# Cross-attention, then a shared gated and routed-expert feed-forward, with layer norms

A Trainium2 kernel in raw Bass, and a series of changes to it. Each change is traced through the code, then its result is given.

The kernel gives each engine its own instruction stream, and most engines walk one common list, `steps`, taking the branches that concern them. Projection jobs use four PSUM banks in turn. K and Q results are split into three bf16 parts through `TMP` and `parts`, stored to DRAM, and loaded back by `sp` into the stacked slots `QS` and `KS`. Score units, row maxima, attention sums, the second layer norm, the router and the expert products then follow, with maxima and most later products passing through a two-deep ring of PSUM bank pairs. Counted semaphores alone order the engines and DMA queues: `kq_hi`, `kq_mid` and `kq_split` carry the splits, `stk_loaded` the slots, and `ring_full` and `ring_empty` the ring.

## The inputs

The reference program's inputs, by name, type and shape:

~~~text
x: float32 [2, 512, 256]
ctx_1024: float32 [2, 1024, 256]
L0_xattn_W_Q: float32 [256, 256]
L0_xattn_b_Q: float32 [256]
L0_xattn_W_K: float32 [256, 256]
L0_xattn_b_K: float32 [256]
L0_xattn_W_V: float32 [256, 256]
L0_xattn_b_V: float32 [256]
L0_xattn_W_O: float32 [256, 256]
L0_xattn_b_O: float32 [256]
L0_ffn_router_w: float32 [8, 256]
L0_ffn_router_bias: float32 [8]
L0_ffn_sw1: float32 [256, 512]
L0_ffn_sw3: float32 [256, 512]
L0_ffn_sw2: float32 [512, 256]
L0_ffn_ew1: float32 [8, 256, 256]
L0_ffn_ew2: float32 [8, 256, 256]
~~~

## The kernel

This version passes the check below. Parts that the changes do not touch are left out, as marked.

~~~python
from contextlib import ExitStack
import concourse.bass as bass
from concourse import mybir
F32 = mybir.dt.float32
F32R = mybir.dt.float32r
BF16 = mybir.dt.bfloat16
ALU = mybir.AluOpType
ACT = mybir.ActivationFunctionType
AX = mybir.AxisListType
P = 128
B, S, T, D = 2, 512, 1024, 256
NH, DK = 16, 16
NE, HS = 8, 512
N = 512
KT = D // P
GH = 4
NG = B * NH // GH
HG = NH // GH
QT = S // P
KP = T // P // 2
UG = GH * KP
NU = NG * UG
LEAD = 22
TERMS = 6
KROWS = TERMS * DK
EPS = 1e-5
BF16_ONES = 1.0 + 2.0 ** -9 - 2.0 ** -16
SLOTS = 3
PR = 8
HR = 7
EW = 6
def xattn_ffn(nc, x, ctxT, wqT, wkT, wvT, woP, smalls, bias_rows, sw1, sw3, sw2, ew1, ew2, out):
    splits = [("w", 0), ("c", 0, 0), ("c", 0, 1), ("w", 1), ("w", 2), ("c", 1, 0), ("c", 1, 1)]
    jobs = [("T", 0, 0, 0), ("T", 0, 1, 0), ("K", 0, 0, 0), ("K", 0, 0, 1), ("Q", 0, 0, 0),
            ("K", 0, 1, 0), ("K", 0, 1, 1), ("Q", 0, 1, 0)] + [("V", 0, i, 0) for i in range(4)]
    jobs += [("T", 1, 0, 0), ("T", 1, 1, 0)]
    for m in range(2):
        jobs += [("K", 1, m, 0), ("K", 1, m, 1), ("Q", 1, m, 0)]
    jobs += [("V", 1, i, 0) for i in range(4)] + [("B", 0, 0, 0)]
    NJ = len(jobs)
    POOL_MID = 9
    kq_jobs = [j for j in jobs if j[0] in "KQ"]
    kq_of = {j: c for c, j in enumerate(kq_jobs)}
    def job_frees(i, upto):
        return sum(1 for n in range(upto) if n % 4 == i)
    def around_unit(n):
        todo = []
        m = n + LEAD
        if m < NU:
            todo += [("max", m)]
        g1 = (m - UG - 2) // UG
        if (m - UG - 2) % UG == 0 and 0 < g1 < NG:
            todo += [("negmax", g1)]
# ... lines 54 to 58 left out
        if 0 <= g < NG:
            if r == 3:
                todo += [("evac", g)]
            if r == 5:
                todo += [("recip", g)]
            if g < NG - 1:
                if r == 9:
                    todo += [("sums", g)]
                if r == 11:
                    todo += [("norm", g)]
                if r == 14 and g % HG == HG - 1:
                    todo += [("oproj", g // HG)]
        if n == 6 * UG + 1:
            todo += [("stats2", 0)]
        if n == 6 * UG + 4:
            todo += [("rstd2", 0)]
        if n == 6 * UG + 6:
            todo += [("norm2", 0)]
        if n == 6 * UG + 9:
            todo += [("xpose2", 0)]
        if n == 6 * UG + 13:
            todo += [("router", 0)]
        return todo
    steps = [("stats", 0), ("split", 0), ("rstd", 0), ("split", 1), ("norm1", 0), ("split", 2), ("split", 3)]
    steps += [("job", 0), ("job", 1), ("job", 2), ("mid", 0), ("mid", 1), ("split", 4), ("job", 3), ("mid", 2), ("job", 4)]
    steps += [("stats", 1), ("mid", 3), ("rstd", 1), ("job", 5), ("mid", 4), ("norm1", 1), ("job", 6)]
    steps += [("mid", 5), ("ones", 0), ("job", 7), ("split", 5), ("mid", 6), ("split", 6), ("mid", 7), ("ones", 1)]
    m = 0
    for n in range(8, NJ):
        steps.append(("job", n))
        if n == 13:
            steps.append(("wo",))
        if m < UG and n >= 11:
            steps.append(("max", m))
            m += 1
        if n > 8:
            steps.append(("mid", n - 1))
    steps += [("mid", NJ - 1), ("clear",), ("ones", 2)] + [("max", i) for i in range(m, UG)]
    steps += [("negmax", 0)] + [("max", m) for m in range(UG, LEAD)]
    for n in range(NU + 6):
        if n < NU:
            steps.append(("unit", n))
        steps += around_unit(n)
    pairs = [(tb, k) for tb in range(2) for k in range(4 + NE)]
    steps += [("h", 0), ("h", 1), ("sums", NG - 1), ("norm", NG - 1), ("h", 2), ("h", 3), ("oproj", 1)]
    for p in range(4, len(pairs)):
        tb, k = pairs[p]
        if p == 6:
            steps += [("stats2", 1), ("rstd2", 1), ("norm2", 1)]
        steps.append(("h", p))
        if p == 8:
            steps += [("xpose2", 1)]
        if p == 9:
            steps += [("router", 1)]
        if k == 4:
            steps.append(("y", tb * (NE + 1)))
        elif k > 4:
            steps.append(("y", tb * (NE + 1) + k - 4))
        elif k == 0:
            steps.append(("y", tb * (NE + 1) - 1))
    steps.append(("y", 2 * (NE + 1) - 1))
# ... lines 120 to 123 left out
    def y_of_entry(i):
        tb, k = i // (4 + 2 * NE), i % (4 + 2 * NE)
        return tb * (NE + 1) + (0 if k < 4 else 1 + (k - 4) // 2)
    def entry_of_pair(p):
        tb, k = pairs[p]
        return tb * (4 + 2 * NE) + (k if k < 4 else 4 + 2 * (k - 4))
    NSW = 6
    NCH = NSW + 2 * 2 * NE
    sw_src = [sw1[0:P, :], sw1[P:D, :], sw3[0:P, :], sw3[P:D, :],
              sw2[0:2 * P, :].rearrange("(k p) n -> p k n", p=P), sw2[2 * P:, :].rearrange("(k p) n -> p k n", p=P)]
    EARLY = NSW + EW
    def chunk_src(c):
        if c < NSW:
            return sw_src[c]
        q = (c - NSW) // 2 % NE
        return (ew1, ew2)[(c - NSW) % 2][q].rearrange("(k p) n -> p k n", p=P)
    with ExitStack() as ctx:
        def sb(name, shape, dt):
            return ctx.enter_context(nc.sbuf_tensor(name, shape, dt))
        def sem(name):
            return ctx.enter_context(nc.semaphore(name))
        psum = ctx.enter_context(nc.psum_tensor("psum", [P, 8, N], F32))
# ... lines 146 to 149 left out
        SWH = sb("SWH", [P, NSW, 1024], F32R)
        WH = sb("WH", [P, 10, N], F32R)
        XT = sb("XT", [P, 8, N], F32R)
        PB = sb("PB", [P, PR, 2 * N], F32)
        VA = sb("VA", [P, B, 8, NH, DK + 1], F32)
        QS = [sb(f"QS{i}", [P, GH, S], BF16) for i in range(SLOTS)]
        KS = [sb(f"KS{i}", [P, GH, T], BF16) for i in range(SLOTS)]
        RAW = sb("RAW", [P, 2, N], F32)
        TMP = sb("TMP", [P, 4, N], F32)
        PARTS = sb("PARTS", [P, 2, 3, N], BF16)
# ... lines 160 to 192 left out
        WK, WQ, WV = 0, 1, 2
# ... lines 194 to 196 left out
        U, RC, RU = TMP[:, 0, :], TMP[:, 1, :], TMP[:, 3, :]
# ... lines 198 to 203 left out
        qs_d = nc.dram_tensor("qs_d", (B, 2, 3, 2, DK, GH, S), BF16, kind="Internal").ap()
        ks_d = nc.dram_tensor("ks_d", (B, 2, 3, 2, DK, GH, T), BF16, kind="Internal").ap()
# ... lines 206 to 216 left out
        std_ready = sem("std_ready")
        dve_chain = sem("dve_chain")
        xn_ready = sem("xn_ready")
        split_hi = sem("split_hi")
        w_lo = sem("w_lo")
        ctx_lo = sem("ctx_lo")
        pool_split = sem("pool_split")
        pool_chain = sem("pool_chain")
        jobs_done = sem("jobs_done")
        job_free = [sem(f"job_free{i}") for i in range(4)]
        xt_hi = sem("xt_hi")
        kq_hi = sem("kq_hi")
        kq_rest = sem("kq_rest")
        kq_mid = sem("kq_mid")
        kq_split = sem("kq_split")
        kq_stored = [sem(f"kq_stored{c}") for c in range(len(kq_jobs))]
        stk_loaded = [sem(f"stk_loaded{i}") for i in range(SLOTS)]
        bias_loaded = [sem(f"bias_loaded{i}") for i in range(2)]
        ring_full = sem("ring_full")
        ring_empty = sem("ring_empty")
        negm_ready = sem("negm_ready")
        scores_done = sem("scores_done")
        exp_done = sem("exp_done")
        pv_done = sem("pv_done")
        u_ready = sem("u_ready")
# ... lines 242 to 259 left out
        def ring_bank(st, i=0):
            return bank[4 + 2 * (ring_at[st] % 2) + i]
        def kq_count(b, m):
            return 3 * (2 * b + m)
        @block.sync
        def _(sp):
            cT = ctxT.rearrange("(k p) t -> p k t", p=P)
            xt = x.rearrange("(t p) d -> p t d", p=P)
            sp.dma_start(x_sb[:, 0:4, :], xt[:, 0:4, :]).then_inc(ld_x[0], 16)
            sp.dma_start(wraw[:, WK], wkT.rearrange("(k p) n -> p k n", p=P)).then_inc(ld_w[WK], 16)
            for tb in range(2):
                sp.dma_start(craw[:, :, tb * N:(tb + 1) * N], cT[:, :, tb * N:(tb + 1) * N]).then_inc(ld_ctx[tb], 16)
            sp.dma_start(wraw[:, WQ], wqT.rearrange("(k p) n -> p k n", p=P)).then_inc(ld_w[WQ], 16)
            sp.dma_start(small[:, :], smalls).then_inc(ld_small, 16)
            sp.dma_start(x_sb[:, 4:8, :], xt[:, 4:8, :]).then_inc(ld_x[1], 16)
            sp.dma_start(wraw[:, WV], wvT.rearrange("(k p) n -> p k n", p=P)).then_inc(ld_w[WV], 16)
            sp.dma_start(craw[:, :, T:], cT[:, :, T:]).then_inc(ld_ctx[2], 16)
            sp.dma_start(woraw, woP).then_inc(ld_wo, 16)
            sp.dma_start(rows[:, :], bias_rows.rearrange("(a n) -> a n", a=1).broadcast_to([P, D + NE]))\
              .then_inc(ld_rows, 16)
            def load_stack(g):
                b, hg, s = g // HG, g % HG, g % SLOTS
                if hg % 2 == 0:
                    for c in range(kq_count(b, hg // 2), kq_count(b, hg // 2) + 3):
                        sp.wait_ge(kq_stored[c], 16)
                if g == 2:
                    sp.wait_ge(jobs_done, jobs.index(("T", 1, 1, 0)) + 1)
                if g >= SLOTS:
                    sp.wait_ge(scores_done, 2 * UG * (g - SLOTS + 1))
                row = 0
                for n in (3, 2, 1):
                    rows = slice(row, row + n * DK)
                    sp.dma_start(QS[s][rows, :, :].rearrange("r j t -> r (j t)"),
                                 qs_d[b, hg // 2, 3 - n:4 - n, hg % 2].rearrange("o d j t -> o d (j t)")
                                 .broadcast_to([n, DK, GH * S])).then_inc(stk_loaded[s], 16)
                    sp.dma_start(KS[s][rows, :, :].rearrange("r j t -> r (j t)"),
                                 ks_d[b, hg // 2, 0:n, hg % 2].rearrange("p d j t -> p d (j t)"))\
                        .then_inc(stk_loaded[s], 16)
                    row += n * DK
            def load_bias(g):
                sp.wait_ge(ring_empty, ring_at[("negmax", g)] + 1)
                for c in range(2):
                    sp.dma_start(QS[g % SLOTS][KROWS + c:KROWS + c + 1, :, :],
                                 nrow[GH * c:GH * c + GH, g % 2, :]).then_inc(bias_loaded[g % 2], 16)
            def load_chunk(c):
                if c == 0:
                    sp.wait_ge(kq_stored[11], 16)
                if c >= 2:
                    sp.wait_ge(w_split, c - 1)
                dst = RAW[:, c % 2, :]
                if c >= 4:
                    dst = dst.rearrange("p (k n) -> p k n", k=2)
                sp.dma_start(dst, chunk_src(c)).then_inc(wraw_loaded[c % 2], 16)
            for c, (kind, b, m, tb) in enumerate(kq_jobs):
                sp.wait_ge(kq_split, c + 1)
                dst = qs_d[b, m] if kind == "Q" else ks_d[b, m, :, :, :, :, tb * N:(tb + 1) * N]
                sp.dma_start(dst.rearrange("p l d j t -> (l d j) p t"), parts[c % 3])\
                    .then_inc(kq_stored[c], 16)
                if c == 2:
                    load_stack(0)
                if c == 4:
                    load_stack(1)
                if c == 8:
                    load_stack(2)
            load_bias(0)
            for g in range(NG):
                if g + 1 < NG:
                    load_bias(g + 1)
                if g + SLOTS < NG:
                    load_stack(g + SLOTS)
                sp.wait_ge(u_ready, g + 1)
                sp.dma_start(sums16[:, :], U[DK::32, :]).then_inc(su_loaded, 16)
                sp.wait_ge(su_recip, g + 1)
                sp.dma_start(RU[DK::32, :], rsum16[:, :]).then_inc(ru_loaded, 16)
                for c in range(2 * g, min(2 * g + 2, EARLY)):
                    load_chunk(c)
            for c in range(EARLY, NCH):
                load_chunk(c)
            for tb in range(2):
                sp.wait_ge(ring_empty, ring_at[("y", (tb + 1) * (NE + 1) - 1)] + 1)
                sp.dma_start(out.rearrange("(t p) d -> p t d", p=P)[:, 4 * tb:4 * tb + 4, :],
                             x_sb[:, 4 * tb:4 * tb + 4, :]).then_inc(stored, 16)
            sp.wait_ge(stored, 32)
        @block.gpsimd
        def _(pool):
# ... lines 345 to 354 left out
            pool.memset(RU, 0.0).then_inc(ru_zero, 1)
            pool.memset(VA[:, :, :, :, DK:DK + 1], 1.0).then_inc(consts, 1)
            for e in range(NE):
                pool.memset(desc[:, e:e + 1], float(NE - e)).then_inc(consts, 1)
            thirds = 0
            for st in steps:
                if st[0] == "split" and splits[st[1]][0] == "c":
                    _, b, tb = splits[st[1]]
                    c0 = b * T + tb * N
                    pool.wait_ge(split_hi, st[1] + 1)
                    pool.tensor_tensor(ctx_hl[1][:, :, c0:c0 + N], craw[:, :, c0:c0 + N],
                                       raw(ctx_hl[0][:, :, c0:c0 + N]), ALU.subtract).then_inc(ctx_lo, 1)
                    lows = 2 * b + tb + 1
                elif st[0] == "mid" and jobs[st[1]][0] in "KQ":
                    n = st[1]
                    c = kq_of[jobs[n]]
                    if c >= POOL_MID:
                        pool.wait_ge(kq_hi, c + 1)
                        pool.wait_ge(job_free[n % 4], n // 4 + 1)
                        pool.tensor_tensor(TMP[:, c % 3, :], TMP[:, c % 3, :], parts[c % 3][:, 0, :], ALU.subtract)\
                            .then_inc(kq_rest, 1)
                        pool.wait_ge(kq_rest, c - POOL_MID + 1)
                        pool.tensor_scalar(parts[c % 3][:, 1, :], TMP[:, c % 3, :], 1.0, 1.0, ALU.mult, ALU.mult)\
                            .then_inc(kq_mid, 1)
                    pool.wait_ge(kq_mid, c + 1)
                    pool.tensor_tensor(parts[c % 3][:, 2, :], TMP[:, c % 3, :], parts[c % 3][:, 1, :], ALU.subtract)\
                        .then_inc(kq_split, 1)
                    thirds += 1
                elif st[0] == "ones":
                    pool.wait_ge(consts, 3 + 1 + NE)
                    pool.wait_ge(kq_split, thirds)
                    pool.wait_ge(ctx_lo, lows)
                    if st[1] == 2:
                        pool.wait_ge(pool_split, 2)
                        pool.wait_ge(jobs_done, jobs.index(("T", 1, 1, 0)) + 1)
                    pool.memset(KS[st[1]][KROWS:KROWS + 2, :, :].bitcast(F32), BF16_ONES).then_inc(ones, 1)
                    pool.wait_ge(ones, st[1] + 1)
                elif st[0] == "wo":
                    pool.wait_ge(ld_small, 16)
                    pool.tensor_scalar(rw[:, 0], rw_raw, 1.0, 1.0, ALU.mult, ALU.mult).then_inc(pool_chain, 1)
                    pool.wait_ge(ld_wo, 16)
                    pool.tensor_scalar(wo_hl[0], woraw, 1.0, 1.0, ALU.mult, ALU.mult).then_inc(pool_chain, 1)
                    pool.wait_ge(pool_chain, 2)
                    pool.tensor_tensor(rw[:, 1], rw_raw, raw(rw[:, 0]), ALU.subtract).then_inc(pool_split, 1)
                    pool.tensor_tensor(wo_hl[1], woraw, raw(wo_hl[0]), ALU.subtract).then_inc(pool_split, 1)
            pool.wait_ge(xn_ready, 8)
            pool.wait_ge(job_free[(NJ - 1) % 4], job_frees((NJ - 1) % 4, NJ))
            for t in range(8):
                pool.tensor_tensor(x_sb[:, t, :], x_sb[:, t, :], bo_sb[:, :], ALU.add).then_inc(bo_added, 1)
            def split_chunk(c):
# ... lines 405 to 407 left out
                else:
                    s = (c - NSW) % EW
                    hi, lo = R1[:, s, 0:N], R1[:, s, N:]
                    if c == NSW:
                        pool.wait_ge(jobs_done, NJ)
                    if c >= EARLY:
                        q = (c - EARLY) // 2
                        pool.wait_ge(ring_full, ring_at[("y", q // NE * (NE + 1) + 1 + q % NE)] + 1)
                pool.tensor_scalar(hi, RAW[:, c % 2, :], 1.0, 1.0, ALU.mult, ALU.mult).then_inc(pool_chain, 1)
                pool.wait_ge(pool_chain, 3 + c)
                pool.tensor_tensor(lo, RAW[:, c % 2, :], raw(hi), ALU.subtract).then_inc(w_split, 1)
            for g in range(NG):
                for c in range(2 * g, min(2 * g + 2, EARLY)):
                    split_chunk(c)
                pool.wait_ge(a_hi, g + 1)
                pool.tensor_tensor(ao[g % HG][1], RC, raw(ao[g % HG][0]), ALU.subtract).then_inc(a_lo, 1)
            for c in range(EARLY, NCH):
                split_chunk(c)
        @block.scalar
        def _(act):
            def deviation(n, ts):
                act.wait_ge(var_ready, n)
                act.activation(std[:, ts], ve[:, ts], ACT.Sqrt).then_inc(std_ready, 1)
            def split_high(i):
                it = splits[i]
                if it[0] == "w":
                    act.wait_ge(ld_w[it[1]], 16)
                    act.activation(w_hl[it[1]][0], wraw[:, it[1]], ACT.Copy).then_inc(split_hi, 1)
                else:
                    act.wait_ge(ld_ctx[it[2] if it[1] == 0 else 2], 16)
                    c0 = it[1] * T + it[2] * N
                    act.activation(ctx_hl[0][:, :, c0:c0 + N], craw[:, :, c0:c0 + N], ACT.Copy).then_inc(split_hi, 1)
            def job(n):
                kind, b, m, tb = jobs[n]
                if kind == "T":
                    act.wait_ge(jobs_done, n + 1)
                    act.activation(xt_hl[0][:, m, b, :], bank[n % 4][:, :], ACT.Copy).then_inc(xt_hi, 1)
                if kind == "V":
                    act.wait_ge(jobs_done, n + 1)
                    act.activation(VA[:, b, 2 * m:2 * m + 2, :, 0:DK],
                                   bank[n % 4].rearrange("p (t h d) -> p t h d", t=2, h=NH), ACT.Copy)\
                       .then_inc(job_free[n % 4], 1)
                if kind in "KQ":
                    c = kq_of[jobs[n]]
                    act.wait_ge(jobs_done, n + 1)
                    if c == 0:
                        act.wait_ge(ld_small, 16)
                    if c >= 3:
                        act.wait_ge(kq_split, c - 2)
                        act.wait_ge(kq_stored[c - 3], 16)
                    bias = bqk[:, m:m + 1] if kind == "Q" else bqk[:, 2 + m:3 + m]
                    act.activation(TMP[:, c % 3, :], bank[n % 4][:, :], ACT.Identity, bias=bias).then_inc(kq_hi, 1)
                    act.activation(parts[c % 3][:, 0, :], bank[n % 4][:, :], ACT.Identity, bias=bias)\
                        .then_inc(job_free[n % 4], 1)
            def unit(n):
                if n >= PR:
                    act.wait_ge(pv_done, 2 * (n // 4) - 2)
                elif n == 0:
                    act.wait_ge(pool_split, 2)
                    act.wait_ge(w_lo, 3)
                    act.wait_ge(ctx_lo, 4)
                for i in range(2):
                    act.wait_ge(scores_done, 2 * n + i + 1)
                    act.activation(PB[:, n % PR, i * N:(i + 1) * N], bank[(2 * n + i) % 3], ACT.Exp,
                                   scale=DK ** -0.5).then_inc(exp_done, 1)
            def hidden(p):
                tb, k = pairs[p]
                act.wait_ge(h_full, p + 1)
                if p == 0:
                    act.wait_ge(pv_done, 2 * (NU // 4 - 1))
                for i in range(1 if k < 4 else 2):
                    e = entry_of_pair(p) + i
                    if e >= 4:
                        act.wait_ge(ht_ready, e - 3)
                    act.activation(PB[:, e % 4, N:], bank[2 * (p % 2) + i], ACT.Silu if k < 4 else ACT.Gelu)\
                       .then_inc(g_ready, 1)
            for st in steps:
                if st[0] == "split":
                    split_high(st[1])
                elif st[0] == "job":
                    job(st[1])
                elif st[0] in ("rstd", "rstd2"):
                    deviation(st[1] + (1 if st[0] == "rstd" else 3), slice(4 * st[1], 4 * st[1] + 4))
                elif st[0] == "unit":
                    unit(st[1])
                elif st[0] == "evac":
                    g = st[1]
                    act.wait_ge(pv_done, 2 * (g + 1) * KP)
                    if g:
                        act.wait_ge(ring_empty, ring_at[("sums", g - 1)] + 1)
                    else:
                        act.wait_ge(kq_split, len(kq_jobs))
                        act.wait_ge(acc_zero, 1)
                    act.activation(U, acc, ACT.Copy).then_inc(u_ready, 1)
                elif st[0] == "norm":
                    g = st[1]
                    act.wait_ge(ring_empty, ring_at[("sums", g)] + 1)
                    if g == 0:
                        act.wait_ge(jobs_done, NJ)
                    if g == HG:
                        act.wait_ge(ring_full, ring_at[("oproj", 0)] + 1)
                    act.activation(ao[g % HG][0], RC, ACT.Copy).then_inc(a_hi, 1)
                elif st[0] == "xpose2":
                    b = st[1]
                    act.wait_ge(ring_full, ring_at[st] + 1)
                    for i in range(2):
                        act.activation(xt_hl[0][:, i, b, :], ring_bank(st, i), ACT.Copy).then_inc(t2_hi, 1)
# ... lines 515 to 522 left out
        def _(dve):
            chain = [0]
            def link(ins):
                chain[0] += 1
                ins.then_inc(dve_chain, 1)
                dve.wait_ge(dve_chain, chain[0])
            def layer_stats(tiles):
                for t in tiles:
                    last = dve.bn_stats(stats[:, t, :], x_sb[:, t, :])
                link(last)
                for t in tiles:
                    last = dve.bn_aggr(mv[:, t, :], stats[:, t, :])
                link(last)
                ts = slice(tiles[0], tiles[-1] + 1)
                dve.tensor_scalar(ve[:, ts], mv[:, ts, 1], EPS, None, ALU.add).then_inc(var_ready, 1)
            def refine_rstd(n, ts):
                dve.wait_ge(std_ready, n)
                link(dve.reciprocal(rstd0[:, ts], std[:, ts]))
                link(dve.tensor_tensor(nt1[:, ts], rstd0[:, ts], rstd0[:, ts], ALU.mult))
                link(dve.tensor_tensor(nt2[:, ts], nt1[:, ts], ve[:, ts], ALU.mult))
                link(dve.tensor_scalar(nt1[:, ts], nt2[:, ts], -0.5, 1.5, ALU.mult, ALU.add))
                link(dve.tensor_tensor(rstd[:, ts], rstd0[:, ts], nt1[:, ts], ALU.mult))
            def normalise(t):
                dve.tensor_scalar(xn[:, t, :], x_sb[:, t, :], mv[:, t, 0:1], rstd[:, t:t + 1],
                                  ALU.subtract, ALU.mult).then_inc(xn_ready, 1)
            def split_low(i):
                it = splits[i]
                if it[0] == "w":
                    dve.wait_ge(split_hi, i + 1)
                    dve.tensor_tensor(w_hl[it[1]][1], wraw[:, it[1]], raw(w_hl[it[1]][0]), ALU.subtract)\
                        .then_inc(w_lo, 1)
            def job(n):
                kind, b, m, tb = jobs[n]
                if kind == "T":
                    i = 2 * b + m
                    dve.wait_ge(xt_hi, i + 1)
                    dve.tensor_tensor(xt_hl[1][:, m, b, :], bank[n % 4][:, :], raw(xt_hl[0][:, m, b, :]), ALU.subtract)\
                        .then_inc(job_free[n % 4], 1)
                if kind in "KQ" and kq_of[jobs[n]] < POOL_MID:
                    c = kq_of[jobs[n]]
                    dve.wait_ge(kq_hi, c + 1)
                    dve.wait_ge(job_free[n % 4], n // 4 + 1)
                    link(dve.tensor_tensor(TMP[:, c % 3, :], TMP[:, c % 3, :], parts[c % 3][:, 0, :], ALU.subtract))
                    dve.tensor_copy(parts[c % 3][:, 1, :], TMP[:, c % 3, :]).then_inc(kq_mid, 1)
                if kind == "B":
                    dve.wait_ge(jobs_done, n + 1)
                    dve.wait_ge(ld_rows, 16)
                    dve.tensor_tensor(bo_sb[:, :], bank[n % 4][:, 0:D], bo_sb[:, :], ALU.add)\
                       .then_inc(job_free[n % 4], 1)
            def route(st):
                b = st[1]
# ... lines 574 to 583 left out
                dve.wait_ge(rt_logits, b + 1)
                dve.tensor_copy(rs[:, 0, 0:1], lg[:, 0, 0:1]).then_inc(ring_empty, 1)
                dve.wait_ge(rt_exp, b + 1)
                bc = lambda v: v.broadcast_to([P, 4, NE])
# ... lines 588 to 593 left out
                def first_max(oh):
                    link(dve.tensor_reduce(col(0), sel_, AX.X, ALU.max))
                    link(dve.tensor_tensor(eq, sel_, bc(col(0)), ALU.is_equal))
                    link(dve.tensor_tensor(w_, eq, bc(dsv), ALU.mult))
                    link(dve.tensor_reduce(col(1), w_, AX.X, ALU.max))
                    link(dve.tensor_tensor(oh, w_, bc(col(1)), ALU.is_equal))
# ... lines 600 to 613 left out
            def hidden(p):
                tb, k = pairs[p]
                for i in range(1 if k < 4 else 2):
# ... lines 617 to 620 left out
                    if k < 4:
                        dve.tensor_tensor(gt, gt, bank[2 * (p % 2) + 1], ALU.mult).then_inc(h_free[p % 2], 1)
                        dve.wait_ge(h_free[p % 2], shared_before(pairs, p))
                    if e >= HR:
                        dve.wait_ge(ring_full, ring_at[("y", y_of_entry(e - HR))] + 1)
                    elif e == 2:
                        dve.wait_ge(ring_full, ring_at[("oproj", 1)] + 1)
                    link(dve.tensor_copy(hi, gt))
                    dve.tensor_tensor(lo, gt, raw(hi), ALU.subtract).then_inc(ht_ready, 1)
            def add_y(y):
                tb, k = y // (NE + 1), y % (NE + 1)
                ring_wait(("y", y))
                for t in range(4):
# ... lines 634 to 637 left out
                    else:
                        last = dve.scalar_tensor_tensor(out=dst, in0=src, scalar=comb[:, 4 * tb + t, k - 1:k],
                                                        in1=dst, op0=ALU.mult, op1=ALU.add)
                last.then_inc(ring_empty, 1)
                dve.wait_ge(ring_empty, ring_at[("y", y)] + 1)
            def ring_wait(st):
                dve.wait_ge(ring_full, ring_at[st] + 1)
            def maxima(m):
                g, r = m // UG, m % UG
                ring_wait(("max", m))
                k0 = 4 + 2 * (ring_at[("max", m)] % 2)
                dve.tensor_reduce(negm[:, g % 2, r // QT, r % QT:r % QT + 1],
                                  psum[:, k0:k0 + 2, :].rearrange("p a n -> p (a n)"), AX.X, ALU.max, negate=True)\
                   .then_inc(ring_empty, 1)
                if r == UG - 1:
                    dve.wait_ge(ring_empty, ring_at[("max", m)] + 1)
                    nv = negm[:, g % 2].rearrange("p j q -> p q j")
                    link(dve.tensor_copy(nhl[:, g % 2, :, 0, :], nv))
                    dve.tensor_tensor(nhl[:, g % 2, :, 1, :], nv, nhl[:, g % 2, :, 0, :], ALU.subtract)\
                       .then_inc(negm_ready, 1)
            def xt_low(i, b, src):
                dve.wait_ge(t2_hi, 2 * b + i + 1)
                return dve.tensor_tensor(xt_hl[1][:, i, b, :], src, raw(xt_hl[0][:, i, b, :]), ALU.subtract)
            for st in steps:
                if st[0] == "mid":
                    job(st[1])
                elif st[0] == "clear":
                    dve.wait_ge(job_free[3], job_frees(3, NJ))
                    dve.memset(acc, 0.0).then_inc(acc_zero, 1)
                elif st[0] == "split":
                    split_low(st[1])
                elif st[0] == "stats":
                    dve.wait_ge(ld_x[st[1]], 16)
                    layer_stats(range(4 * st[1], 4 * st[1] + 4))
                elif st[0] == "norm1":
                    refine_rstd(1 + st[1], slice(4 * st[1], 4 * st[1] + 4))
                    for t in range(4 * st[1], 4 * st[1] + 4):
                        normalise(t)
                elif st[0] == "stats2":
                    b = st[1]
                    dve.wait_ge(ring_empty, ring_at[("oproj", b)] + 1)
                    layer_stats(range(4 * b, 4 * b + 4))
                elif st[0] == "norm2":
                    b = st[1]
                    if b == 0:
                        dve.wait_ge(scores_done, 2 * 6 * UG)
                    refine_rstd(3 + b, slice(4 * b, 4 * b + 4))
                    for t in range(4 * b, 4 * b + 4):
                        normalise(t)
                elif st[0] == "xpose2":
                    b = st[1]
                    ring_wait(st)
                    xt_low(0, b, ring_bank(st, 0))
                    xt_low(1, b, ring_bank(st, 1)).then_inc(ring_empty, 1)
                elif st[0] == "router":
                    route(st)
                elif st[0] == "max":
                    maxima(st[1])
                elif st[0] == "negmax":
# ... lines 697 to 701 left out
                    if g >= 2:
                        dve.wait_ge(bias_loaded[g % 2], 32 * (g // 2))
                    dve.tensor_copy(nrow[:, g % 2, :], src[0:2 * GH, :]).then_inc(ring_empty, 1)
                elif st[0] == "sums":
                    g = st[1]
                    ring_wait(st)
                    src = ring_bank(st)
                    if g:
                        dve.wait_ge(a_lo, g)
                    dve.tensor_tensor(RC, src[:, :], U, ALU.mult).then_inc(ring_empty, 1)
                elif st[0] == "recip":
                    dve.wait_ge(su_loaded, 16 * (st[1] + 1))
# ... lines 714 to 716 left out
                elif st[0] == "oproj":
# ... lines 718 to 720 left out
                    for i in range(2):
                        t = 4 * b + 2 * i
                        dst = x_sb[:, t:t + 2, :]
                        last = dve.tensor_tensor(dst, ring_bank(st, i).rearrange("p (t n) -> p t n", t=2), dst, ALU.add)
                    last.then_inc(ring_empty, 1)
                elif st[0] == "h":
                    hidden(st[1])
# ... lines 728 to 730 left out
        def _(pe):
            def product(dst, a_hl, b_hl, first=True, last=True):
                for i, (u, v) in enumerate(((0, 0), (0, 1), (1, 0))):
                    r = pe.matmul(dst, a_hl[u], b_hl[v], start=first and i == 0, stop=last and i == 2)
                return r
            def job(n):
                kind, b, m, tb = jobs[n]
                o = bank[n % 4]
                if n >= 4:
                    pe.wait_ge(job_free[n % 4], n // 4)
                if kind == "B":
                    pe.wait_ge(ld_small, 16)
                    pe.wait_ge(ld_wo, 16)
                    for hg in range(HG):
                        r = pe.matmul(o[:, 0:D], bv_sb[:, hg:hg + 1].broadcast_to([P, P]), woraw[:, hg, :],
                                      start=(hg == 0), stop=(hg == HG - 1))
                elif kind == "T":
                    pe.wait_ge(xn_ready, 4 * b + 4)
                    pe.wait_ge(consts, 2)
                    for t in range(4):
                        r = pe.transpose(o[:, t * P:(t + 1) * P], xn[:, 4 * b + t, m * P:(m + 1) * P], ident[:, :])
                elif kind == "K":
                    pe.wait_ge(w_lo, 1)
                    pe.wait_ge(ctx_lo, 2 * b + tb + 1)
                    c0 = b * T + tb * N
                    for kt in range(KT):
                        r = product(o[:, :], [w[:, kt, m * P:(m + 1) * P] for w in w_hl[WK]],
                                    [c[:, kt, c0:c0 + N] for c in ctx_hl], kt == 0, kt == KT - 1)
                elif kind == "Q":
                    pe.wait_ge(w_lo, 2)
                    for kt in range(KT):
                        t = jobs.index(("T", b, kt, 0))
                        pe.wait_ge(job_free[t % 4], t // 4 + 1)
                    for kt in range(KT):
                        r = product(o[:, :], [w[:, kt, m * P:(m + 1) * P] for w in w_hl[WQ]],
                                    [t[:, kt, b, :] for t in xt_hl], kt == 0, kt == KT - 1)
                else:
                    pe.wait_ge(w_lo, 3)
                    pe.wait_ge(ctx_lo, 2 * b + (1 if m < 2 else 2))
                    for t in range(2):
                        c0 = b * T + (2 * m + t) * P
                        for kt in range(KT):
                            r = product(o[:, t * D:(t + 1) * D], [c[:, kt, c0:c0 + P] for c in ctx_hl],
                                        [w[:, kt, :] for w in w_hl[WV]], kt == 0, kt == KT - 1)
                r.then_inc(jobs_done, 1)
            def ring_wait(st):
                if ring_at[st] >= 2:
                    pe.wait_ge(ring_empty, ring_at[st] - 1)
            for st in steps:
                if st[0] == "job":
                    job(st[1])
                elif st[0] == "unit":
# ... lines 783 to 786 left out
                    if r == 0:
                        pe.wait_ge(bias_loaded[g % 2], 32 * (g // 2 + 1))
                        if g < SLOTS:
                            pe.wait_ge(ones, g + 1)
                        pe.wait_ge(stk_loaded[s], 96 * (g // SLOTS + 1))
                    for i in range(2):
                        t = 2 * n + i
                        if t < 3:
                            pe.wait_ge(job_free[t], job_frees(t, NJ))
                        else:
                            pe.wait_ge(exp_done, t - 2)
# ... lines 798 to 800 left out
                elif st[0] == "max":
# ... lines 802 to 804 left out
                    if r == 0:
                        pe.wait_ge(stk_loaded[s], 96 * (g // SLOTS + 1))
                    ring_wait(st)
                    for half in range(2):
# ... lines 809 to 919 left out
def raw(ap):
    return ap.bitcast(F32)
def shared_before(pairs, p):
    return sum(1 for i in range(p + 1) if i % 2 == p % 2 and pairs[i][1] < 4)
_OUTS = [((1024, 256), 'float32')]
def kernel(**inputs):
# ... lines 926 to 931 left out
    def by_d(v):
        return v.reshape(-1, HG, GH, DK).transpose(0, 1, 3, 2).reshape(v.shape)
    def padded(v):
        rows = v.reshape(HG, GH, DK, -1).transpose(1, 2, 0, 3)
        out = _np.zeros((GH, 32, HG, v.shape[-1]), v.dtype)
        out[:, :DK] = rows
        return out.reshape(P, HG, -1)
# ... lines 939 to 952 left out
    for name, v in data.items():
        v = _np.ascontiguousarray(v)
        arrays[f"in_{name}_dram"] = v
        args.append(nc.dram_tensor(f"in_{name}_dram", v.shape, _mybir.dt.from_np(v.dtype), kind="ExternalInput").ap())
    args.append(nc.dram_tensor("out_0_dram", (B * S, D), F32, kind="ExternalOutput").ap())
# ... lines 958 to 961 left out
~~~

## The check

Each version is built for the chip and then run in the instruction-level simulator with its race detector on. The run must end, and the outputs must be finite and agree with the reference within bounds. A version can fail by a data race (a PSUM bank conflict among them), a semaphore race, a deadlock, NaN or inf, wrong values, a read of memory that it has not written, or a refusal by the build. The simulator fills memory that was never written with NaN and refuses most reads of bytes that still belong to an earlier tile.

## Change 1, to the kernel above

~~~diff
--- before.py
+++ after.py
@@ -38,7 +38,6 @@
         jobs += [("K", 1, m, 0), ("K", 1, m, 1), ("Q", 1, m, 0)]
     jobs += [("V", 1, i, 0) for i in range(4)] + [("B", 0, 0, 0)]
     NJ = len(jobs)
-    POOL_MID = 9
     kq_jobs = [j for j in jobs if j[0] in "KQ"]
     kq_of = {j: c for c, j in enumerate(kq_jobs)}
     def job_frees(i, upto):
@@ -68,32 +67,26 @@
                     todo += [("norm", g)]
                 if r == 14 and g % HG == HG - 1:
                     todo += [("oproj", g // HG)]
-        if n == 6 * UG + 1:
-            todo += [("stats2", 0)]
-        if n == 6 * UG + 4:
-            todo += [("rstd2", 0)]
-        if n == 6 * UG + 6:
-            todo += [("norm2", 0)]
-        if n == 6 * UG + 9:
+        if n == 6 * UG + 2:
+            todo += [("ln2", 0)]
+        if n == 6 * UG + 8:
             todo += [("xpose2", 0)]
         if n == 6 * UG + 13:
             todo += [("router", 0)]
         return todo
     steps = [("stats", 0), ("split", 0), ("rstd", 0), ("split", 1), ("norm1", 0), ("split", 2), ("split", 3)]
-    steps += [("job", 0), ("job", 1), ("job", 2), ("mid", 0), ("mid", 1), ("split", 4), ("job", 3), ("mid", 2), ("job", 4)]
-    steps += [("stats", 1), ("mid", 3), ("rstd", 1), ("job", 5), ("mid", 4), ("norm1", 1), ("job", 6)]
+    steps += [("job", 0), ("job", 1), ("job", 2), ("mid", 0), ("mid", 1), ("job", 3), ("mid", 2), ("job", 4)]
+    steps += [("stats", 1), ("mid", 3), ("rstd", 1), ("job", 5), ("mid", 4), ("norm1", 1), ("job", 6), ("split", 4)]
     steps += [("mid", 5), ("ones", 0), ("job", 7), ("split", 5), ("mid", 6), ("split", 6), ("mid", 7), ("ones", 1)]
     m = 0
     for n in range(8, NJ):
         steps.append(("job", n))
-        if n == 13:
-            steps.append(("wo",))
         if m < UG and n >= 11:
             steps.append(("max", m))
             m += 1
         if n > 8:
             steps.append(("mid", n - 1))
-    steps += [("mid", NJ - 1), ("clear",), ("ones", 2)] + [("max", i) for i in range(m, UG)]
+    steps += [("mid", NJ - 1), ("clear",), ("wo",), ("ones", 2)] + [("max", i) for i in range(m, UG)]
     steps += [("negmax", 0)] + [("max", m) for m in range(UG, LEAD)]
     for n in range(NU + 6):
         if n < NU:
@@ -104,7 +97,7 @@
     for p in range(4, len(pairs)):
         tb, k = pairs[p]
         if p == 6:
-            steps += [("stats2", 1), ("rstd2", 1), ("norm2", 1)]
+            steps.append(("ln2", 1))
         steps.append(("h", p))
         if p == 8:
             steps += [("xpose2", 1)]
@@ -226,7 +219,6 @@
         job_free = [sem(f"job_free{i}") for i in range(4)]
         xt_hi = sem("xt_hi")
         kq_hi = sem("kq_hi")
-        kq_rest = sem("kq_rest")
         kq_mid = sem("kq_mid")
         kq_split = sem("kq_split")
         kq_stored = [sem(f"kq_stored{c}") for c in range(len(kq_jobs))]
@@ -277,11 +269,13 @@
             sp.dma_start(woraw, woP).then_inc(ld_wo, 16)
             sp.dma_start(rows[:, :], bias_rows.rearrange("(a n) -> a n", a=1).broadcast_to([P, D + NE]))\
               .then_inc(ld_rows, 16)
-            def load_stack(g):
+            def load_stack(g, which="KQ"):
                 b, hg, s = g // HG, g % HG, g % SLOTS
                 if hg % 2 == 0:
-                    for c in range(kq_count(b, hg // 2), kq_count(b, hg // 2) + 3):
-                        sp.wait_ge(kq_stored[c], 16)
+                    for kind, first, last in (("K", 0, 2), ("Q", 2, 3)):
+                        for c in range(kq_count(b, hg // 2) + first, kq_count(b, hg // 2) + last):
+                            if kind in which:
+                                sp.wait_ge(kq_stored[c], 16)
                 if g == 2:
                     sp.wait_ge(jobs_done, jobs.index(("T", 1, 1, 0)) + 1)
                 if g >= SLOTS:
@@ -366,16 +360,7 @@
                                        raw(ctx_hl[0][:, :, c0:c0 + N]), ALU.subtract).then_inc(ctx_lo, 1)
                     lows = 2 * b + tb + 1
                 elif st[0] == "mid" and jobs[st[1]][0] in "KQ":
-                    n = st[1]
-                    c = kq_of[jobs[n]]
-                    if c >= POOL_MID:
-                        pool.wait_ge(kq_hi, c + 1)
-                        pool.wait_ge(job_free[n % 4], n // 4 + 1)
-                        pool.tensor_tensor(TMP[:, c % 3, :], TMP[:, c % 3, :], parts[c % 3][:, 0, :], ALU.subtract)\
-                            .then_inc(kq_rest, 1)
-                        pool.wait_ge(kq_rest, c - POOL_MID + 1)
-                        pool.tensor_scalar(parts[c % 3][:, 1, :], TMP[:, c % 3, :], 1.0, 1.0, ALU.mult, ALU.mult)\
-                            .then_inc(kq_mid, 1)
+                    c = kq_of[jobs[st[1]]]
                     pool.wait_ge(kq_mid, c + 1)
                     pool.tensor_tensor(parts[c % 3][:, 2, :], TMP[:, c % 3, :], parts[c % 3][:, 1, :], ALU.subtract)\
                         .then_inc(kq_split, 1)
@@ -486,7 +471,7 @@
                     split_high(st[1])
                 elif st[0] == "job":
                     job(st[1])
-                elif st[0] in ("rstd", "rstd2"):
+                elif st[0] in ("rstd", "ln2"):
                     deviation(st[1] + (1 if st[0] == "rstd" else 3), slice(4 * st[1], 4 * st[1] + 4))
                 elif st[0] == "unit":
                     unit(st[1])
@@ -558,7 +543,7 @@
                     dve.wait_ge(xt_hi, i + 1)
                     dve.tensor_tensor(xt_hl[1][:, m, b, :], bank[n % 4][:, :], raw(xt_hl[0][:, m, b, :]), ALU.subtract)\
                         .then_inc(job_free[n % 4], 1)
-                if kind in "KQ" and kq_of[jobs[n]] < POOL_MID:
+                if kind in "KQ":
                     c = kq_of[jobs[n]]
                     dve.wait_ge(kq_hi, c + 1)
                     dve.wait_ge(job_free[n % 4], n // 4 + 1)
@@ -673,14 +658,12 @@
                     refine_rstd(1 + st[1], slice(4 * st[1], 4 * st[1] + 4))
                     for t in range(4 * st[1], 4 * st[1] + 4):
                         normalise(t)
-                elif st[0] == "stats2":
-                    b = st[1]
-                    dve.wait_ge(ring_empty, ring_at[("oproj", b)] + 1)
-                    layer_stats(range(4 * b, 4 * b + 4))
-                elif st[0] == "norm2":
+                elif st[0] == "ln2":
                     b = st[1]
                     if b == 0:
                         dve.wait_ge(scores_done, 2 * 6 * UG)
+                    dve.wait_ge(ring_empty, ring_at[("oproj", b)] + 1)
+                    layer_stats(range(4 * b, 4 * b + 4))
                     refine_rstd(3 + b, slice(4 * b, 4 * b + 4))
                     for t in range(4 * b, 4 * b + 4):
                         normalise(t)
~~~

The change gives `dve` every K/Q middle split, merges the second layer norm's three steps into `ln2`, moves `("split", 4)` and `("wo",)` later, and gives `load_stack` a `which` argument. Two things are to be checked: whether `dve` and `act` pass `var_ready` and `std_ready` through `ln2` without a circular wait, and whether everything the moved splits read stays intact until they run.

On `dve`, `ln2` runs `layer_stats`, which raises `var_ready`, and only then `refine_rstd(3 + b, ...)`, which waits for `std_ready`. `act` takes the same step into `deviation`, waits for `var_ready` 3 or 4 and raises `std_ready`. The two `stats` and two `rstd` steps bring these semaphores to 2, so the two `ln2` steps give exactly 3 and 4. Both engines follow one `steps` order, so what `act` does ahead of `ln2` needs nothing behind it on `dve`. `scores_done` 192 comes with unit 95, and the step stands behind unit 98. No circle forms.

`("split", 4)` reads `wraw[:, WV]`; `("wo",)` reads `woraw` and `rw_raw`. Before the first exponential goes into `PB`, `unit(0)` waits for `pool_split` 2, `w_lo` 3 and `ctx_lo` 4, which marks `PB` as the buffer laid over `wraw` and `woraw`, so these outlast both moves; `rw_raw` lies in `small`, which nothing rewrites. Split 4 still precedes splits 5 and 6, which keeps `split_hi` at `i + 1`, and precedes job 8, the first to wait for `w_lo` 3. On `pool`, `wo` precedes `("ones", 2)`, whose wait for `pool_split` 2 its own instructions meet.

Verdict: it passes the check.

Result: the version passed the check.

## Change 2, to the kernel above

This one passes the check and is taken as given; some later changes start from it.

~~~diff
--- before.py
+++ after.py
@@ -486,6 +486,14 @@
                     split_high(st[1])
                 elif st[0] == "job":
                     job(st[1])
+                elif st[0] == "load_k":
+                    for c in range(2):
+                        act.wait_ge(kq_stored[c], 16)
+                    for i, n in enumerate((3, 2, 1)):
+                        row = sum((3, 2, 1)[:i]) * DK
+                        act.dma_start(KS[0][row:row + n * DK, :, :].rearrange("r j t -> r (j t)"),
+                                      ks_d[0, 0, 0:n, 0].rearrange("p d j t -> p d (j t)"))\
+                            .then_inc(stk_loaded[0], 16)
                 elif st[0] in ("rstd", "rstd2"):
                     deviation(st[1] + (1 if st[0] == "rstd" else 3), slice(4 * st[1], 4 * st[1] + 4))
                 elif st[0] == "unit":
~~~

## Change 3, on top of change 2

~~~diff
--- before.py
+++ after.py
@@ -38,6 +38,7 @@
         jobs += [("K", 1, m, 0), ("K", 1, m, 1), ("Q", 1, m, 0)]
     jobs += [("V", 1, i, 0) for i in range(4)] + [("B", 0, 0, 0)]
     NJ = len(jobs)
+    LAST_KQ = jobs.index(("Q", 1, 1, 0))
     POOL_MID = 9
     kq_jobs = [j for j in jobs if j[0] in "KQ"]
     kq_of = {j: c for c, j in enumerate(kq_jobs)}
@@ -81,8 +82,8 @@
         return todo
     steps = [("stats", 0), ("split", 0), ("rstd", 0), ("split", 1), ("norm1", 0), ("split", 2), ("split", 3)]
     steps += [("job", 0), ("job", 1), ("job", 2), ("mid", 0), ("mid", 1), ("split", 4), ("job", 3), ("mid", 2), ("job", 4)]
-    steps += [("stats", 1), ("mid", 3), ("rstd", 1), ("job", 5), ("mid", 4), ("norm1", 1), ("job", 6)]
-    steps += [("mid", 5), ("ones", 0), ("job", 7), ("split", 5), ("mid", 6), ("split", 6), ("mid", 7), ("ones", 1)]
+    steps += [("mid", 3), ("load_k",), ("mid", 4), ("stats", 1), ("job", 5), ("rstd", 1), ("job", 6), ("mid", 5)]
+    steps += [("norm1", 1), ("ones", 0), ("job", 7), ("split", 5), ("mid", 6), ("split", 6), ("mid", 7), ("ones", 1)]
     m = 0
     for n in range(8, NJ):
         steps.append(("job", n))
@@ -292,9 +293,10 @@
                     sp.dma_start(QS[s][rows, :, :].rearrange("r j t -> r (j t)"),
                                  qs_d[b, hg // 2, 3 - n:4 - n, hg % 2].rearrange("o d j t -> o d (j t)")
                                  .broadcast_to([n, DK, GH * S])).then_inc(stk_loaded[s], 16)
-                    sp.dma_start(KS[s][rows, :, :].rearrange("r j t -> r (j t)"),
-                                 ks_d[b, hg // 2, 0:n, hg % 2].rearrange("p d j t -> p d (j t)"))\
-                        .then_inc(stk_loaded[s], 16)
+                    if g:
+                        sp.dma_start(KS[s][rows, :, :].rearrange("r j t -> r (j t)"),
+                                     ks_d[b, hg // 2, 0:n, hg % 2].rearrange("p d j t -> p d (j t)"))\
+                            .then_inc(stk_loaded[s], 16)
                     row += n * DK
             def load_bias(g):
                 sp.wait_ge(ring_empty, ring_at[("negmax", g)] + 1)
~~~

The change places `("load_k",)` in `steps`, reorders the first-half steps around it, and has `sp` skip the K loads of group 0. Two things are to be checked: whether `act` can wait for `kq_stored[0]` and `kq_stored[1]` there without blocking what those stores need, and whether the loads from both queues bring `stk_loaded[0]` to exactly 96 for group 0.

`act` reaches `load_k` behind its jobs 2, 3 and 4. Jobs 2 and 3 are c = 0 and 1, and `act` has already raised `kq_hi` and `job_free` for them. `dve` and `pool` split them in `("mid", 2)` and `("mid", 3)`, both ahead of `load_k` in `steps`, which brings `kq_split` to 2. `sp` waits only for `kq_split` 1 and 2 before these first two stores. Nothing on that path lies behind `load_k`, so both `kq_stored` waits are met. The later `("rstd", 1)` waits for `var_ready` 2 from `("stats", 1)`, which on `dve` needs nothing of `act` past its job 4.

For group 0, `load_k` issues three K loads and `sp`, with `if g:` false, three Q loads. Six loads of 16 make 96, the value `pe` awaits, so it passes only when all have landed. K rows 48 + 32 + 16 go to `KS[0]` from `act` alone; their source is `ks_d[0, 0]`, filled by the two awaited stores. The earlier load takes nothing still needed: jobs 5 to 11 were already unordered against the load of this slot and the later ones behind it, and what job 4 reads, `xt_hl` and `w_hl[WQ]`, jobs 7 and 16 read again. Groups 3 and 6 take all six loads on `sp`, for 192 and 288.

Verdict: it passes the check.

Result: the version passed the check.

## Change 4, on top of change 3

~~~diff
--- before.py
+++ after.py
@@ -89,13 +89,18 @@
         steps.append(("job", n))
         if n == 13:
             steps.append(("wo",))
-        if m < UG and n >= 11:
+        for _ in range(min(2, UG - m) if n >= 12 else 0):
             steps.append(("max", m))
             m += 1
         if n > 8:
             steps.append(("mid", n - 1))
-    steps += [("mid", NJ - 1), ("clear",), ("ones", 2)] + [("max", i) for i in range(m, UG)]
-    steps += [("negmax", 0)] + [("max", m) for m in range(UG, LEAD)]
+        if n == LAST_KQ:
+            steps += [("mid", n)] + [("max", i) for i in range(m, UG)] + [("negmax", 0)]
+            m = UG
+        if n > LAST_KQ:
+            steps.append(("max", m))
+            m += 1
+    steps += [("mid", NJ - 1), ("clear",), ("ones", 2)] + [("max", i) for i in range(m, LEAD)]
     for n in range(NU + 6):
         if n < NU:
             steps.append(("unit", n))
~~~

The change places the group 0 `max` steps two per job, puts `negmax` right after the last K/Q job, and spreads later `max` steps over the remaining jobs. Two things are to be checked: whether `steps` holds each job's `mid` exactly once, keeping `TMP`, `parts` and `kq_split` right, and whether the earlier `max` steps' waits on `stk_loaded` and the ring can all be met.

`LAST_KQ` is 19. In pass n = 19 the loop appends `("mid", 18)`, and the new branch adds `("mid", 19)`. In pass n = 20, `steps.append(("mid", n - 1))` appends `("mid", 19)` again. Job 19 is c = 11, so `pool` takes it in `TMP[:, 2, :]`. Its first run raises `kq_rest` to 3. The second finds `kq_hi` 12 and `job_free[3]` 5 standing, subtracts the high part from `TMP` once more and raises `kq_rest` to 4, but `pool.wait_ge(kq_rest, c - POOL_MID + 1)` asks for 3, already reached. The following `tensor_scalar` reads `TMP` without a wait for that write.

The GPSIMD page has each core finish its share before the next instruction, so a chip may well keep this pair in order. It is harmed all the same: the second run rewrites `parts[2]` with wrong values while the store released by `kq_split` 12 may be reading it.

The maxima of group 0 start beside job 12 and need `stk_loaded[0]` 96, fed by jobs 2 to 4; `dve` empties the ring in step order. Those waits can be met. The repeated split is a data race.

Verdict: it fails with a data race.

Result: the version failed with a data race.

~~~text
RaceCondition: Single-core race (core 0)
READ(TMP) without proper synchronization with prior op WRITE(TMP) which is Pool instruction #50, but this READ is only synchronized with Pool instructions through #48.
Prior Instruction I-377 :  PL TensorTensor wait:S[job_free3]>=5 out=[dt.float32@TMP_set+1024:[[2048, 128], [1, 512]]] in=[dt.float32@TMP_set+1024:[[2048, 128], [1, 512]], dt.bfloat16@RAW_set:[[2048, 128], [1, 512]]] op=AluOpType.subtract  update:S[kq_rest]++1
[cut]
~~~

## Change 5, on top of change 1

~~~diff
--- before.py
+++ after.py
@@ -38,6 +38,7 @@
         jobs += [("K", 1, m, 0), ("K", 1, m, 1), ("Q", 1, m, 0)]
     jobs += [("V", 1, i, 0) for i in range(4)] + [("B", 0, 0, 0)]
     NJ = len(jobs)
+    POOL_MID = 9
     kq_jobs = [j for j in jobs if j[0] in "KQ"]
     kq_of = {j: c for c, j in enumerate(kq_jobs)}
     def job_frees(i, upto):
@@ -283,12 +284,14 @@
                 row = 0
                 for n in (3, 2, 1):
                     rows = slice(row, row + n * DK)
-                    sp.dma_start(QS[s][rows, :, :].rearrange("r j t -> r (j t)"),
-                                 qs_d[b, hg // 2, 3 - n:4 - n, hg % 2].rearrange("o d j t -> o d (j t)")
-                                 .broadcast_to([n, DK, GH * S])).then_inc(stk_loaded[s], 16)
-                    sp.dma_start(KS[s][rows, :, :].rearrange("r j t -> r (j t)"),
-                                 ks_d[b, hg // 2, 0:n, hg % 2].rearrange("p d j t -> p d (j t)"))\
-                        .then_inc(stk_loaded[s], 16)
+                    if "K" in which:
+                        sp.dma_start(KS[s][rows, :, :].rearrange("r j t -> r (j t)"),
+                                     ks_d[b, hg // 2, 0:n, hg % 2].rearrange("p d j t -> p d (j t)"))\
+                            .then_inc(stk_loaded[s], 16)
+                    if "Q" in which:
+                        sp.dma_start(QS[s][rows, :, :].rearrange("r j t -> r (j t)"),
+                                     qs_d[b, hg // 2, 3 - n:4 - n, hg % 2].rearrange("o d j t -> o d (j t)")
+                                     .broadcast_to([n, DK, GH * S])).then_inc(stk_loaded[s], 16)
                     row += n * DK
             def load_bias(g):
                 sp.wait_ge(ring_empty, ring_at[("negmax", g)] + 1)
@@ -309,8 +312,10 @@
                 dst = qs_d[b, m] if kind == "Q" else ks_d[b, m, :, :, :, :, tb * N:(tb + 1) * N]
                 sp.dma_start(dst.rearrange("p l d j t -> (l d j) p t"), parts[c % 3])\
                     .then_inc(kq_stored[c], 16)
+                if c == 1:
+                    load_stack(0, "K")
                 if c == 2:
-                    load_stack(0)
+                    load_stack(0, "Q")
                 if c == 4:
                     load_stack(1)
                 if c == 8:
~~~

The change splits `load_stack(0)` into a K part issued after the second K/Q store and a Q part after the third, issues K before Q elsewhere, and defines `POOL_MID`. Two things are to be checked: whether nothing still needs the bytes of `KS[0]` when the earlier K loads write them, and whether `stk_loaded[0]` reaches 96 only after both parts have landed.

The K part writes rows 48 + 32 + 16 of `KS[0]`, that is 0 to 95, while the `ones` memset on `pool` writes rows 96 and 97. It is issued once `kq_stored[0]` and `kq_stored[1]` reach 16, so jobs 2 and 3 are done and split. The version it starts from loads the slot after the third store, from job 4, with jobs 5 to 11 unordered against it and the later ones behind it; nothing they need can lie there. Job 4 itself reads `xt_hl` and `w_hl[WQ]`, bytes that jobs 7 and 16 read again, so they lie elsewhere too. The bytes are free. In both parts `sp` waits only on stores it has already issued, so it does not block itself.

`load_stack(0, "K")` issues three loads and `load_stack(0, "Q")` three, after `kq_stored[2]`. Six times 16 is 96. The DMA page says that only the full increment of a load means its data has landed, and 96 needs all six. `pe` waits for 96, so K before Q is harmless. The default `which="KQ"` keeps six loads per call, and group 3 brings 192.

Verdict: it passes the check.

Result: the version passed the check.

## Change 6, on top of change 2

~~~diff
--- before.py
+++ after.py
@@ -81,8 +81,8 @@
         return todo
     steps = [("stats", 0), ("split", 0), ("rstd", 0), ("split", 1), ("norm1", 0), ("split", 2), ("split", 3)]
     steps += [("job", 0), ("job", 1), ("job", 2), ("mid", 0), ("mid", 1), ("split", 4), ("job", 3), ("mid", 2), ("job", 4)]
-    steps += [("stats", 1), ("mid", 3), ("rstd", 1), ("job", 5), ("mid", 4), ("norm1", 1), ("job", 6)]
-    steps += [("mid", 5), ("ones", 0), ("job", 7), ("split", 5), ("mid", 6), ("split", 6), ("mid", 7), ("ones", 1)]
+    steps += [("mid", 3), ("load_k",), ("mid", 4), ("stats", 1), ("job", 5), ("rstd", 1), ("job", 6), ("mid", 5)]
+    steps += [("norm1", 1), ("ones", 0), ("job", 7), ("split", 5), ("mid", 6), ("split", 6), ("mid", 7), ("ones", 1)]
     m = 0
     for n in range(8, NJ):
         steps.append(("job", n))
~~~

The change places `("load_k",)` in `steps` after `("mid", 3)` and moves the second half's `stats`, `rstd` and `norm1` steps later. Two things are to be checked: whether `act` can wait for `kq_stored[0]` and `kq_stored[1]` there without a circular wait, and whether `load_k` and `load_stack(0)` together write `KS[0]` once and bring `stk_loaded[0]` to the 96 awaited.

`act` reaches `load_k` behind jobs 2, 3 and 4. For c = 0 and 1, `act` has raised `kq_hi` and `job_free`; `dve` and `pool` split them in `("mid", 2)` and `("mid", 3)`, ahead of `load_k`; `sp` stores them after `kq_split` 1 and 2. None of this stands behind `load_k`, so the waits for `kq_stored[0]` and `kq_stored[1]` are met without a circle.

`load_k` then sends three K loads to rows 0 to 95 of `KS[0]` on the queue of `act`. `sp` still calls `load_stack(0)` after the third store, and its loop issues three K loads to the same rows from the same `ks_d[0, 0]`. Before them `sp` waits for `kq_stored` 0, 1 and 2, never for `stk_loaded[0]`. The DMA page says that only an awaited completion semaphore orders two DMAs. Two queues therefore write `KS[0]` unordered, a data race.

The count is also wrong: nine loads bring 144, so 96 can stand with Q rows still missing, which would harm a chip. `pe` first awaits it beside job 11, and 96 cannot stand before the first K write of `sp` is issued.

Verdict: it fails with a data race.

Result: the version failed with a data race.

~~~text
RaceCondition: Single-core race (core 0)
WRITE(KS0) without proper synchronization with prior op WRITE(KS0) that updates stk_loaded0 to 16, but this WRITE only waited on stk_loaded0 >= 0. Both are SDMA packets (numbered per (queue, engine) ring, over the whole run, in the order their producers registered them): prior is packets on HWDGE queue of Activation (qActDynamicHW) engines 0,1,2 (#0 on engine 0); current is packets on HWDGE queue of SP (qSPDynamicHW) engines 0,1,2 (#15 on engine 0): different DMA queues, and nothing but a waited semaphore orders packets across queues. Remedy: wait the earlier DMA's semaphore before issuing the [cut]
[cut]
~~~
